# A change to a kernel

A Trainium2 kernel in raw Bass. Each change is traced through the code before it is run; then its result is given, and at the end why.

## The inputs

The reference program's inputs, by name, type and shape:

~~~text
L0_attn_inputs: float32 [8, 512, 256]
L0_attn_W_qkv: float32 [256, 4096]
L0_attn_W_out: float32 [2048, 256]
L0_ffn_alpha: float32 []
L0_ffn_w_gate: float32 [256, 8]
L0_ffn_b_gate: float32 [8]
L0_ffn_W1m: float32 [256, 1024]
L0_ffn_b1m: float32 [1024]
L0_ffn_W2m: float32 [1024, 256]
L0_ffn_b2m: float32 [256]
L0_ffn_W1e: float32 [8, 256, 1024]
L0_ffn_b1e: float32 [8, 1024]
L0_ffn_W2e: float32 [8, 1024, 256]
L0_ffn_b2e: float32 [8, 256]
L1_attn_W_write: float32 [256, 256]
L1_attn_W_read: float32 [256, 256]
L1_attn_decay: float32 [4]
L1_attn_log_alpha: float32 [4]
L1_ffn_g1: float32 [256]
L1_ffn_g2: float32 [256]
L1_ffn_wq: float32 [256, 256]
L1_ffn_wk: float32 [256, 64]
L1_ffn_wv: float32 [256, 64]
L1_ffn_wo: float32 [256, 256]
L1_ffn_gate: float32 [256, 4]
L1_ffn_w1: float32 [4, 256, 768]
L1_ffn_w2: float32 [4, 768, 256]
L1_ffn_w3: float32 [4, 256, 768]
~~~

## The kernel

This version passes the check below. Parts that the changes do not touch are left out, as marked.

~~~python
from contextlib import ExitStack
import concourse.bass as bass
import numpy as np
from concourse import mybir
F32 = mybir.dt.float32
F32R = mybir.dt.float32r
U32 = mybir.dt.uint32
ALU = mybir.AluOpType
ACT = mybir.ActivationFunctionType
AX = mybir.AxisListType
ds = bass.ds
P = 128
B, S, D = 8, 512, 256
# ... lines 14 to 25 left out
    def sem(name):
        held = ctx.enter_context(nc.semaphore(name))
        if spent is not None:
            spent.append(held)
        return held
# ... lines 31 to 36 left out
        sb, ps, sem = hold(ctx, nc, spent)
# ... lines 38 to 144 left out
        sb, ps, sem = hold(ctx, nc, spent)
# ... lines 146 to 215 left out
def network_phase(nc, x_dram, w1_all, w2_all, b1_all, b2_all, ident, rows, coef, xh_dram, xl_dram, acc, x1_dram,
                  spent):
    R = B * NF
    with ExitStack() as ctx:
        sb, ps, sem = hold(ctx, nc)
# ... lines 221 to 259 left out
        def _(sp):
# ... lines 261 to 270 left out
            def load_x(b, par):
                at = b * S
                for to, src in ((xh[par], xh_dram), (xl[par], xl_dram)):
                    sp.dma_start(to[:].bitcast(F32), src[:, :, ds(at, S)]).then_inc(x_loaded[par], 16)
# ... lines 275 to 476 left out
        sb, ps, sem = hold(ctx, nc, spent)
# ... lines 478 to 848 left out
        sb, ps, sem = hold(ctx, nc)
# ... lines 850 to 1098 left out
                    mix(b)
QH = 16
QD = D // QH
KV1 = 4
REP = QH // KV1
VP = 32
STEPS1 = KV1 * REP
PIECES = 3
WIDTH = 2 * S + S // 2
BLOCK_AT = [0, S + P, 2 * S, S]
M_ROW = 3 * QD
PROJ = {"q0": 0, "q1": P, "kk": 2 * P, "v": 3 * P}
PROJ_COLS = 3 * P + KV1 * QD
QUARTER = P // 4
def q_features():
    m, block, half, h, r = np.ix_(range(2), range(2), range(2), range(4), range(QD // 2))
    return (m * P + block * 64 + h * QD + half * (QD // 2) + r).reshape(-1)
def rope_tables():
    inv = (1.0 / 10000.0 ** (np.arange(0, QD, 2, dtype=np.float32) / np.float32(QD))).astype(np.float32)
    angle = (np.arange(S, dtype=np.float32)[:, None] * inv[None, :]).astype(np.float32)
    angle = np.concatenate([angle, angle], -1).T
    cos, sin = np.cos(angle).astype(np.float32), np.sin(angle).astype(np.float32)
    sin[:QD // 2] *= -1.0
    d = q_features()[0:P] % QD
    cos_q, sin_q = cos[d], sin[d]
    cos, sin = np.tile(cos, (P // QD, 1)), np.tile(sin, (P // QD, 1))
    k_table = np.concatenate([cos[:P // 2], sin[:P // 2]])
    return np.ascontiguousarray(np.stack([-0.25 * cos_q, -0.25 * sin_q, k_table], 1).astype(np.float32))
def spread_tables():
    table = np.zeros((P, 2, 4, P), np.float32)
    for n in range(4):
        for r in range(P):
            e, c, d = r // 64, r % 64 // QD, r % QD
            if c < 3:
                first = 64 * ((n // 2 + c // 2) % 2)
                table[first + QUARTER * (d // 8) + 8 * (2 * (n % 2) + e) + d % 8, 0, n, r] = 1.0
                table[(c % 2) * 64 + n * QD + d, 1, n, r] = 1.0
    return table
def attention_phase(nc, w_proj, w_out, g1, ropes, spreads, ident, y, r1, recip_dram):
    with ExitStack() as ctx:
        sb, ps, sem = hold(ctx, nc)
        wp = sb("aa_wp", [P, KT, PROJ_COLS])
        wo = sb("aa_wo", [P, 2, D])
        g1_sb = sb("aa_g1", [P, KT])
        rope = sb("aa_rope", [P, 3, S])
        spread = sb("aa_spread", [P, 2, 4, P], F32R)
        hidden = sb("aa_hidden", [P, S])
        xrT = sb("aa_xrT", [P, KT, S])
        turn1 = sb("aa_turn1", [P, 3, S])
        turn2 = sb("aa_turn2", [P, 3, S])
        xr = turn2[:, 0:2, :].rearrange("p a (i d) -> p (a i) d", d=D)
        ones = turn1[P // 2:P // 2 + QD, 2, :]
        minusT = turn2[P // 2:P // 2 + 2 * REP, 2, :]
        q_parts = sb("aa_q_parts", [P, 2, 2, S], F32R)
        kk = sb("aa_kk", [P, S], F32R)
        v = [sb(f"aa_v{i}", [P, TT, KV1, VP]) for i in range(2)]
        q_all = [sb(f"aa_q{i}", [P, QH // 2, S], F32R) for i in range(2)]
        k_all = [sb(f"aa_k{i}", [P, 2, KV1, S], F32R) for i in range(2)]
        pT = [sb(f"aa_pT{i}", [P, REP, WIDTH]) for i in range(2)]
        o_sb = sb("aa_o", [P, S])
        o_packed = [sb(f"aa_o_packed{i}", [P, S]) for i in range(2)]
        shares = sb("aa_shares", [P, S])
        oT = sb("aa_oT", [P, 2, S])
        nmax = sb("aa_nmax", [P, 2, TT, REP])
        minus = sb("aa_minus", [P, TT, REP, 2], F32R)
        totals = sb("aa_totals", [P, QD])
        recip = sb("aa_recip", [P, QD])
        late = sb("aa_late", [P, P], F32R)
        twice = sb("aa_twice", [P, 2, P], F32R)
        a_ps = [ps(f"aa_a_ps{i}") for i in range(2)]
        b_ps = [ps(f"aa_b_ps{i}") for i in range(3)]
        o_ps = ps("aa_o_ps")
        m_ps = [ps(f"aa_m_ps{i}") for i in range(2)]
        loaded = sem("aa_loaded")
        tables_loaded = sem("aa_tables_loaded")
        consts = sem("aa_consts")
        cleared = sem("aa_cleared")
        ones_placed = sem("aa_ones_placed")
        set_up = sem("aa_set_up")
        xr_made = sem("aa_xr_made")
# ... lines 1179 to 1185 stand in the diff
        scored = sem("aa_scored")
        masked = sem("aa_masked")
        parted = sem("aa_parted")
        placed = sem("aa_placed")
        pieced = sem("aa_pieced")
        exped = sem("aa_exped")
        weighed = sem("aa_weighed")
        o_out = sem("aa_o_out")
        packed = sem("aa_packed")
        totals_in = sem("aa_totals_in")
        inverted = sem("aa_inverted")
        recip_out = sem("aa_recip_out")
        shares_in = sem("aa_shares_in")
        normed = sem("aa_normed")
# ... lines 1200 to 1208 stand in the diff
            at = (s, slot)
            if at in SAME:
                return n, SAME[at]
            if at in NEXT and n + 1 < B:
                return n + 1, NEXT[at]
            if at in BEFORE and n > 0:
                return n - 1, BEFORE[at]
            return None
        ORDER = [(0, name) for name in FIRST]
        for n in range(B):
            for s in range(STEPS1):
                ORDER.extend(job for job in (side_job(n, s, 0), side_job(n, s, 1)) if job)
        ORDER.extend((B - 1, name) for name in ("out0", "out1"))
        PLACE = {job: i for i, job in enumerate(ORDER)}
        BY_ACT = [name[0] in "Mkpqx" and name != "kk" for _, name in ORDER]
        def bank_of(n, name):
            return m_ps[PLACE[n, name] % 2]
        def made_by(n, name):
            return PLACE[n, name] + 1
        def out_by(i):
            return BY_ACT[0:i + 1].count(BY_ACT[i])
        def group_of(n, s):
            return n * KV1 + s // REP
        @block.sync
        def _(sp):
            for to, src in ((g1_sb, g1), (wp, w_proj.rearrange("(k p) n -> p k n", p=P))):
                sp.dma_start(to[:], src).then_inc(loaded, 16)
            sp.dma_start(rope[:], ropes).then_inc(tables_loaded, 16)
            sp.dma_start(pT[1][:].rearrange("p h c -> p (h c)")[:, 0:2 * S], spreads.rearrange("p a b c -> p (a b c)")).then_inc(tables_loaded, 16)
            sp.dma_start(wo[:], w_out).then_inc(tables_loaded, 16)
            sp.wait_ge(consts, 4)
            for i in range(2):
                for e in range(2):
                    at = 64 * e + M_ROW
                    for g in range(KV1):
                        sp.dma_start(k_all[i][at:at + QD, e, g, :].bitcast(F32), ones).then_inc(ones_placed, 16)
            def exchange(n, m):
# ... lines 1246 to 1252 stand in the diff
                for h in range(REP):
                    at = 64 * (h % 2) + M_ROW
                    sp.dma_start(q_all[n % 2][at:at + 2, 2 * g + h // 2, :].bitcast(F32),
                                 minusT[2 * h:2 * h + 2, :]).then_inc(placed, 16)
            def pack(G):
                pair, low = G // 2, 64 * (G % 2)
                sp.wait_ge(o_out, G + 1)
                sp.dma_start(totals[:], o_sb[QD:P:VP, :].rearrange("h (j c) -> h j c", c=QD)).then_inc(totals_in, 16)
                if pair >= 2:
                    sp.wait_ge(normed, pair - 1)
                for h in range(REP):
                    at = low + QD * h
                    sp.dma_start(o_packed[pair % 2][at:at + QD, :], o_sb[VP * h:VP * h + QD, :]).then_inc(packed, 16)
            def spread_out(G):
                pair, low = G // 2, 64 * (G % 2)
                sp.wait_ge(inverted, G + 1)
                sp.dma_start(recip_dram[G % 2].rearrange("h (j c) -> (h j) c", c=QD), recip[:]).then_inc(recip_out, 16)
                sp.wait_ge(recip_out, 16 * (G + 1))
                if pair >= 1:
                    sp.wait_ge(normed, pair)
                sp.dma_start(shares[low:low + 64, :], recip_dram[G % 2].rearrange("(h a) c -> h a c", a=1)
                             .broadcast_to([REP, QD, S])).then_inc(shares_in, 16)
            exchange(0, 0)
            exchange(0, 1)
# ... lines 1277 to 1289 stand in the diff
            sp.wait_ge(ones_placed, 16 * 4 * KV1)
            sp.wait_ge(placed, 16 * REP * GROUPS)
            sp.wait_ge(totals_in, 16 * GROUPS)
            sp.wait_ge(packed, 16 * REP * GROUPS)
            sp.wait_ge(shares_in, 16 * GROUPS)
        @block.gpsimd
        def _(pool):
            pool.memset(hidden[:], 0.0).then_inc(consts, 1)
            pool.wait_ge(consts, 1)
            pool.memset(ones, 0.0).then_inc(consts, 1)
            pool.wait_ge(consts, 2)
            pool.memset(pT[0][:, :, 0:S], 0.0).then_inc(cleared, 1)
            pool.affine_select(out=hidden[:], in_=hidden[:], compare_op=ALU.is_ge, fill=BIG, base=S - P,
                               pattern=[[-1, S]], channel_multiplier=1).then_inc(consts, 1)
            pool.wait_ge(consts, 3)
            pool.memset(ones[0:2, :], 1.0).then_inc(consts, 1)
            pool.wait_ge(consts, 4)
            for i in range(2):
                for e in range(2):
                    pool.wait_ge(cleared, 2 * i + e + 1)
                    other = slice(64 - 64 * e, P - 64 * e)
                    pool.tensor_copy(k_all[i][other, e, :, :], pT[0][other, :, 0:S]).then_inc(cleared, 1)
            pool.wait_ge(cleared, 5)
            def turn_k(n):
                pool.wait_ge(dve_out, out_by(PLACE[n, "kk"]))
                low = slice(0, P // 2)
                pool.tensor_tensor(turn1[low, 2, :], turn1[low, 2, :], turn2[low, 2, :], ALU.add).then_inc(k_turned, 1)
                pool.wait_ge(k_turned, 2 * n + 1)
                pool.tensor_scalar(kk[low, :], turn1[low, 2, :], 1.0, 1.0, ALU.mult, ALU.mult).then_inc(k_turned, 1)
                pool.wait_ge(k_turned, 2 * n + 2)
# ... lines 1320 to 1326 stand in the diff
                pool.tensor_tensor(turn1[:, m, :], turn1[:, m, :], turn2[:, m, :], ALU.add).then_inc(q_turned, 1)
                pool.wait_ge(q_turned, count + 3)
                pool.tensor_scalar(q_parts[low, m, 0, :], turn1[low, m, :], 1.0, 1.0, ALU.mult, ALU.mult).then_inc(q_turned, 1)
                pool.tensor_scalar(q_parts[high, m, 1, :], turn1[high, m, :], 1.0, 1.0, ALU.mult, ALU.mult).then_inc(q_turned, 1)
                pool.wait_ge(q_turned, count + 5)
                pool.tensor_tensor(q_parts[high, m, 0, :], turn1[low, m, :], q_parts[low, m, 0, :].bitcast(F32), ALU.subtract)\
                    .then_inc(q_turned, 1)
                pool.wait_ge(q_turned, count + 6)
                pool.tensor_tensor(q_parts[low, m, 1, :], turn1[high, m, :], q_parts[high, m, 1, :].bitcast(F32), ALU.subtract)\
                    .then_inc(q_turned, 1)
                pool.wait_ge(q_turned, count + 7)
            turn_k(0)
            turn_q(0, 0)
            turn_q(0, 1)
            for n in range(1, B):
                turn_k(n)
                turn_q(n, 0)
                turn_q(n, 1)
        @block.scalar
        def _(act):
            def exps(n, s, piece):
                done = (n * STEPS1 + s) * PIECES + piece
                N = S if piece < 2 else S // 2
                if s % REP == 0 and piece == 0 and group_of(n, s) >= 2:
                    act.wait_ge(weighed, group_of(n, s) - 1)
                act.wait_ge(pieced, done + 1)
                act.activation(pT[group_of(n, s) % 2][:, s % REP, piece * S:piece * S + N], b_ps[done % 3][:, 0:N], ACT.Exp, scale=-1.0)\
                    .then_inc(exped, 1)
            def take_k(n, g):
                act.wait_ge(made, made_by(n, f"k{g}"))
                for e in range(2):
                    row = slice(64 * e, 64 * e + M_ROW)
                    ins = act.activation(k_all[n % 2][row, e, g, :], bank_of(n, f"k{g}")[row, :], ACT.Copy)
                ins.then_inc(act_out, 1)
            def take_q(n, i):
                act.wait_ge(made, made_by(n, f"p{i}"))
                act.activation(q_all[n % 2][:, i, :], bank_of(n, f"p{i}")[:], ACT.Copy).then_inc(act_out, 1)
            def take_x(n, k):
                act.wait_ge(made, made_by(n, f"x{k}"))
                act.activation(xrT[:, k, :], bank_of(n, f"x{k}")[:], ACT.Copy, scale=g1_sb[:, k:k + 1]).then_inc(act_out, 1)
            def take_raw(n, m):
                act.wait_ge(made, made_by(n, f"q{m}"))
                act.activation(turn1[:, m, :], bank_of(n, f"q{m}")[:], ACT.Copy).then_inc(act_out, 1)
            def take_minus(n, g):
                act.wait_ge(made, made_by(n, f"M{g}"))
                if n * KV1 + g > 0:
                    act.wait_ge(placed, 16 * REP * (n * KV1 + g))
                act.activation(minusT, bank_of(n, f"M{g}")[0:2 * REP, :], ACT.Copy).then_inc(act_out, 1)
            def take_o(G):
                act.wait_ge(weighed, G + 1)
                if G > 0:
                    act.wait_ge(packed, 16 * REP * G)
                    act.wait_ge(totals_in, 16 * G)
                act.activation(o_sb[:], o_ps[:], ACT.Copy).then_inc(o_out, 1)
            def take(job):
                if job and job[1][0] == "x":
                    take_x(job[0], int(job[1][1]))
                if job and job[1][0] == "q":
                    take_raw(job[0], int(job[1][1]))
                if job and job[1][0] == "M":
                    take_minus(job[0], int(job[1][1]))
                if job and job[1][0] == "k" and job[1] != "kk":
                    take_k(job[0], int(job[1][1]))
                if job and job[1][0] == "p":
                    take_q(job[0], int(job[1][1]))
            act.wait_ge(loaded, 32)
            for name in FIRST:
                take((0, name))
            late = None
            for n in range(B):
                for s in range(STEPS1):
                    G = group_of(n, s)
                    exps(n, s, 0)
                    take(late)
                    exps(n, s, 1)
                    take(side_job(n, s, 0))
                    exps(n, s, 2)
                    late = side_job(n, s, 1)
                    if s % REP == 2 and G > 0:
                        take_o(G - 1)
            take_o(GROUPS - 1)
        @block.vector
        def _(dve):
            low, high = slice(0, P // 2), slice(P // 2, P)
            def make_xr(n, i):
                if n > 0:
                    dve.wait_ge(q_turned, 14 * (n - 1) + 7 * (i // 2) + 7)
                dve.tensor_scalar(xr[:, i, :], y[:, n * TT + i, :], r1[:, n * TT + i:n * TT + i + 1], None, ALU.mult)\
                    .then_inc(xr_made, 1)
            def take_k(n):
                dve.wait_ge(made, made_by(n, "kk"))
                bank = bank_of(n, "kk")
                dve.tensor_tensor(turn1[low, 2, :], bank[low, :], rope[low, 2, :], ALU.mult)
                dve.tensor_tensor(turn2[low, 2, :], bank[high, :], rope[high, 2, :], ALU.mult).then_inc(dve_out, 1)
# ... lines 1421 to 1424 left out
            def low_k(n):
                dve.wait_ge(k_turned, 2 * n + 2)
                dve.tensor_tensor(kk[high, :], turn1[low, 2, :], kk[low, :].bitcast(F32), ALU.subtract).then_inc(k_low, 1)
            def take_out(n, half):
                dve.wait_ge(made, made_by(n, f"out{half}"))
                at = y[:, n * TT + 2 * half:n * TT + 2 * half + 2, :].rearrange("p i d -> p (i d)")
                dve.tensor_tensor(at, bank_of(n, f"out{half}")[:], at, ALU.add).then_inc(dve_out, 1)
            def mask(G, h, i):
                done = (G * REP + h) * TT + i
                N = (i + 1) * P
                dve.wait_ge(scored, done + 1)
                dve.tensor_tensor_reduce(out=a_ps[i % 2][:, 0:N], in0=a_ps[i % 2][:, 0:N], in1=hidden[:, S - N:S], scale=1.0,
                                         scalar=BIG, op0=ALU.add, op1=ALU.min, accum_out=nmax[:, G % 2, i, h:h + 1])\
                    .then_inc(masked, 1)
            def part(G):
                dve.wait_ge(masked, (G + 1) * REP * TT)
                if G > 0:
                    dve.wait_ge(made, made_by((G - 1) // KV1, f"M{(G - 1) % KV1}"))
                dve.tensor_scalar(minus[:, :, :, 0], nmax[:, G % 2], -1.0, None, ALU.mult).then_inc(parted, 1)
                dve.wait_ge(parted, 2 * G + 1)
                dve.scalar_tensor_tensor(out=minus[:, :, :, 1], in0=nmax[:, G % 2], scalar=-1.0,
                                         in1=minus[:, :, :, 0].bitcast(F32), op0=ALU.mult, op1=ALU.subtract)\
                    .then_inc(parted, 1)
            def invert(G):
                dve.wait_ge(totals_in, 16 * (G + 1))
                if G > 0:
                    dve.wait_ge(recip_out, 16 * G)
                dve.reciprocal(recip[:], totals[:]).then_inc(inverted, 1)
            def norm(pair):
                dve.wait_ge(packed, 32 * REP * (pair + 1))
                dve.wait_ge(shares_in, 32 * (pair + 1))
                if pair >= 2:
                    dve.wait_ge(made, made_by(pair // 2 - 1, "out1"))
                dve.tensor_tensor(oT[:, pair % 2, :], o_packed[pair % 2][:], shares[:], ALU.mult).then_inc(normed, 1)
            def take(job):
                if not job:
                    return
                n, name = job
                if name == "kk":
                    take_k(n)
                if name == "v":
                    take_v(n)
                if name[0:3] == "out":
                    take_out(n, int(name[3]))
            for i in range(TT):
                make_xr(0, i)
            for i in range(2):
                dve.memset(v[i][:], 1.0)
            dve.wait_ge(tables_loaded, 48)
            dve.tensor_copy(spread[:].rearrange("p a b c -> p (a b c)"), pT[1][:].rearrange("p h c -> p (h c)")[:, 0:2 * S]).then_inc(set_up, 1)
            for i in range(2):
                dve.tensor_copy(twice[:, i, :], ident[:]).then_inc(set_up, 1)
            take_k(0)
            low_k(0)
            dve.wait_ge(consts, 4)
            dve.tensor_copy(late[:], hidden[:, S - P:S]).then_inc(set_up, 1)
            for h in range(REP):
                for i in range(TT):
                    mask(0, h, i)
                if h == 0:
                    take((0, "v"))
            part(0)
            for h in range(REP):
                for i in range(TT):
                    mask(1, h, i)
            for i in range(TT):
                make_xr(1, i)
            for n in range(B):
                for s in range(STEPS1):
                    G, h = group_of(n, s), s % REP
                    if h == 0 and G + 1 < GROUPS:
                        part(G + 1)
                    if G + 2 < GROUPS:
                        for i in range(2):
                            mask(G + 2, h, i)
                    take(side_job(n, s, 0))
                    if h == 0 and G > 1:
                        invert(G - 2)
                    if h == 2 and G > 2 and G % 2 == 1:
                        norm((G - 3) // 2)
                    if G + 2 < GROUPS:
# ... lines 1506 to 1515 stand in the diff
            take_out(B - 1, 0)
            take_out(B - 1, 1)
        @block.tensor
        def _(pe):
            def bank_free(n, name):
                i = PLACE[n, name] - 2
                if i >= 0:
                    pe.wait_ge(act_out if BY_ACT[i] else dve_out, out_by(i))
            def turn_x(n, k):
                pe.wait_ge(xr_made, n * TT + TT)
                bank_free(n, f"x{k}")
                for i in range(TT):
                    ins = pe.transpose(bank_of(n, f"x{k}")[:, P * i:P * i + P], xr[:, i, P * k:P * k + P], ident[:])
                ins.then_inc(made, 1)
            def project(n, name):
                if name == "kk":
                    pe.wait_ge(act_out, out_by(PLACE[n, "x1"]))
                bank_free(n, name)
                for k in range(KT):
                    ins = pe.matmul(bank_of(n, name)[:], wp[:, k, PROJ[name]:PROJ[name] + P], xrT[:, k, :],
                                    start=(k == 0), stop=(k == KT - 1))
                ins.then_inc(made, 1)
            def project_v(n):
                bank_free(n, "v")
                W = KV1 * QD
                for i in range(TT):
                    for k in range(KT):
                        ins = pe.matmul(bank_of(n, "v")[:, i * W:i * W + W], xrT[:, k, i * P:i * P + P],
                                        wp[:, k, PROJ["v"]:PROJ["v"] + W], start=(k == 0), stop=(k == KT - 1))
                ins.then_inc(made, 1)
            def spread_k(n, g):
                bank_free(n, f"k{g}")
                pe.wait_ge(k_low, n + 1)
                pe.matmul(bank_of(n, f"k{g}")[:], spread[:, 1, g, :], kk[:], start=True, stop=True).then_inc(made, 1)
            def spread_q(n, i):
                bank_free(n, f"p{i}")
                m, pair_of = divmod(i, 4)
                pe.wait_ge(q_turned, 14 * n + 7 * m + 7)
                pe.matmul(bank_of(n, f"p{i}")[:], spread[:, 0, pair_of, :], q_parts[:, m, pair_of // 2, :], start=True, stop=True)\
                    .then_inc(made, 1)
            def turn_minus(n, g):
                bank_free(n, f"M{g}")
                pe.wait_ge(parted, 2 * (n * KV1 + g) + 2)
                for i in range(TT):
                    ins = pe.transpose(bank_of(n, f"M{g}")[0:2 * REP, i * P:i * P + P],
                                       minus[:, i].rearrange("p h c -> p (h c)").bitcast(F32), ident[:])
                ins.then_inc(made, 1)
            def project_out(n, half):
                pe.wait_ge(normed, 2 * n + 2)
                bank_free(n, f"out{half}")
                for i in range(2):
                    at = (2 * half + i) * P
                    for pair in range(2):
                        ins = pe.matmul(bank_of(n, f"out{half}")[:, i * D:i * D + D], oT[:, pair, at:at + P], wo[:, pair, :],
                                        start=(pair == 0), stop=(pair == 1))
                ins.then_inc(made, 1)
            def score(G, h, i):
                n, g = divmod(G, KV1)
                head = g * REP + h
                N = (i + 1) * P
                done = (G * REP + h) * TT + i
                if h == 0 and i == 0:
                    pe.wait_ge(act_out, out_by(max(PLACE[n, f"k{g}"], PLACE[n, f"p{2 * g}"])))
                if h == 2 and i == 0:
                    pe.wait_ge(act_out, out_by(PLACE[n, f"p{2 * g + 1}"]))
                if done >= 2:
                    pe.wait_ge(masked, done - 1)
                pe.matmul(a_ps[i % 2][:, 0:N], q_all[n % 2][:, head // 2, N - P:N], k_all[n % 2][:, head % 2, g, 0:N],
                          start=True, stop=True).then_inc(scored, 1)
            def piece(n, s, part):
                G, h = group_of(n, s), s % REP
                g, par = G % KV1, n % 2
                head = g * REP + h
                done = (n * STEPS1 + s) * PIECES + part
                if h == 0 and part == 0:
                    pe.wait_ge(placed, 16 * REP * (G + 1))
                if done >= 3:
                    pe.wait_ge(exped, done - 2)
                blocks = (((0, 0),), ((1, P), (3, 0)), ((2, 0),))[part]
                for k, at in blocks:
# ... lines 1596 to 1611 left out
            def side(job):
# ... lines 1613 to 1617 left out
                if name == "kk" or name[0] == "q":
# ... lines 1619 to 1621 left out
                if name[0] == "k" and name != "kk":
# ... lines 1623 to 1632 left out
            for name in ("kk", "q0"):
                side((0, name))
            pe.wait_ge(set_up, 1)
            for name in ("k0", "p0", "p1"):
# ... lines 1637 to 1639 left out
            for h in range(REP):
                for i in range(TT):
                    score(0, h, i)
                for name in (("v",), ("q1",), ("k1",), ("p2", "p3", "M0"))[h]:
                    side((0, name))
            for h in range(REP):
                for i in range(TT):
                    score(1, h, i)
                for name in (("k2",), ("k3", "p4"), ("p5",), ("p6", "p7"))[h]:
# ... lines 1649 to 1711 left out
def routing_phase(nc, g2, gate, tables, ident, y, w1, w3, w2, w13_raw, w2_raw, w_loaded, owner, places, shares, xg, got,
# ... lines 1713 to 1715 left out
    with ExitStack() as ctx:
        sb, ps, sem = hold(ctx, nc)
# ... lines 1718 to 1777 left out
        def _(sp):
# ... lines 1779 to 1782 left out
            for to in (rows_dram, acc_dram):
                sp.dma_start(to[T:T + SPARE].rearrange("(n p) d -> p n d", p=P), blank[:]).then_inc(stored, 16)
# ... lines 1785 to 1976 left out
def expert_phase(nc, w1, w3, w2, g2, w13_raw, w2_raw, w_loaded, ident, y, owner, places, shares, xg, got, rows_dram,
                 acc_dram, x1_dram, s_dram, out_dram):
    with ExitStack() as ctx:
        sb, ps, sem = hold(ctx, nc)
# ... lines 1981 to 2033 left out
        def _(sp):
            def load_sides(b):
                for to, at in zip(sides(b), (s_view[b], x_view[b])):
                    sp.dma_start(to, at).then_inc(side_loaded[b], 16)
# ... lines 2038 to 2315 left out
~~~

## The check

Each version is built for the chip and then run in the instruction-level simulator with its race detector on. The run must end, and the outputs must be finite and agree with the reference within bounds. A version can fail by a data race, a semaphore race, a deadlock, NaN or inf, wrong values, a read of memory that it has not written, or a refusal by the build. The simulator fills memory that was never written with NaN and refuses most reads of bytes that still belong to an earlier tile.

## Change 1, to the kernel above

~~~diff
--- before.py
+++ after.py
@@ -1179,7 +1179,7 @@
         made = sem("aa_made")
         dve_out = sem("aa_dve_out")
         act_out = sem("aa_act_out")
-        exchanged = sem("aa_exchanged")
+        exchanged = [sem(f"aa_exchanged{m}") for m in range(2)]
         q_turned = sem("aa_q_turned")
         k_turned = sem("aa_k_turned")
         k_low = sem("aa_k_low")
@@ -1200,9 +1200,9 @@
         block = ctx.enter_context(nc.Block())
         GROUPS = B * KV1
         FIRST = ["x0", "x1", "kk", "q0", "k0", "p0", "p1", "v", "q1", "k1", "p2", "p3", "M0", "k2", "k3", "p4", "p5", "p6", "p7"]
-        NEXT = {(0, 0): "x0", (0, 1): "x1", (1, 1): "kk", (2, 0): "q0", (4, 0): "k0", (3, 1): "v", (4, 1): "p0", (5, 1): "p1",
-                (6, 0): "k1", (7, 1): "p2", (9, 1): "p3", (10, 0): "q1", (10, 1): "k2", (11, 0): "k3", (12, 1): "p4",
-                (13, 0): "M0", (13, 1): "p5", (14, 0): "p6", (15, 0): "p7"}
+        NEXT = {(0, 0): "x0", (0, 1): "x1", (1, 1): "q0", (2, 0): "kk", (2, 1): "q1", (3, 1): "v", (4, 0): "k0",
+                (6, 1): "p0", (7, 1): "p1", (8, 1): "p2", (9, 1): "k1", (10, 0): "p3", (11, 0): "k2", (12, 0): "p4",
+                (12, 1): "k3", (13, 0): "M0", (13, 1): "p5", (14, 0): "p6", (15, 0): "p7"}
         SAME = {(1, 0): "M1", (5, 0): "M2", (9, 0): "M3"}
         BEFORE = {(7, 0): "out0", (8, 0): "out1"}
         def side_job(n, s, slot):
@@ -1246,7 +1246,7 @@
                 sp.wait_ge(act_out, out_by(PLACE[n, f"q{m}"]))
                 for block in range(4):
                     to, of = QUARTER * block, QUARTER * (block ^ 1)
-                    sp.dma_start(turn2[to:to + QUARTER, m, :], turn1[of:of + QUARTER, m, :]).then_inc(exchanged, 16)
+                    sp.dma_start(turn2[to:to + QUARTER, m, :], turn1[of:of + QUARTER, m, :]).then_inc(exchanged[m], 16)
             def place(G):
                 n, g = divmod(G, KV1)
                 sp.wait_ge(act_out, out_by(PLACE[n, f"M{g}"]))
@@ -1277,13 +1277,16 @@
             place(0)
             place(1)
             exchange(1, 0)
+            exchange(1, 1)
             for G in range(GROUPS):
                 if G + 2 < GROUPS:
                     place(G + 2)
                 n, g = divmod(G + 1, KV1)
-                if g % 2 == 0 and n + 1 < B:
-                    exchange(n + 1, g // 2)
+                if g == 0 and n + 1 < B:
+                    exchange(n + 1, 0)
                 pack(G)
+                if g == 0 and n + 1 < B:
+                    exchange(n + 1, 1)
                 spread_out(G)
             sp.wait_ge(loaded, 32)
             sp.wait_ge(tables_loaded, 48)
@@ -1320,7 +1323,7 @@
             def turn_q(n, m):
                 count = 14 * n + 7 * m
                 low, high = slice(0, P // 2), slice(P // 2, P)
-                pool.wait_ge(exchanged, 64 * (2 * n + m + 1))
+                pool.wait_ge(exchanged[m], 64 * (n + 1))
                 pool.tensor_tensor(turn1[:, m, :], turn1[:, m, :], rope[:, 0, :], ALU.mult).then_inc(q_turned, 1)
                 pool.tensor_tensor(turn2[:, m, :], turn2[:, m, :], rope[:, 1, :], ALU.mult).then_inc(q_turned, 1)
                 pool.wait_ge(q_turned, count + 2)
@@ -1506,10 +1509,10 @@
                         for i in range(2, TT):
                             mask(G + 2, h, i)
                     take(side_job(n, s, 1))
-                    if s == 2 and n + 1 < B:
+                    if s == 3 and n + 1 < B:
                         low_k(n + 1)
-                    if s in (11, 12, 14, 15) and n + 2 < B:
-                        make_xr(n + 2, (11, 12, 14, 15).index(s))
+                    if s in (9, 10, 14, 15) and n + 2 < B:
+                        make_xr(n + 2, (9, 10, 14, 15).index(s))
             invert(GROUPS - 2)
             invert(GROUPS - 1)
             norm(GROUPS // 2 - 1)
~~~

### Trace

1. The diff, hunk by hunk.
 - Hunk 1: `exchanged` becomes a list of two semaphores, one per m, costing one more semaphore.
 - Hunk 2: `NEXT` is reordered. q0 moves to (1,1), kk to (2,0), q1 to (2,1), and the p and k jobs shift. This changes PLACE, the `m_ps` bank parity and the `out_by` and `made_by` counts of jobs behind the reordered slots.
 - Hunk 3: the exchange DMAs increment `exchanged[m]`.
 - Hunk 4: SP issues exchange(1,1) in its prologue. In the loop exchange(n+1,0) comes before `pack(G)` and exchange(n+1,1) after it, both at g == 0.
 - Hunk 5: Pool waits `exchanged[m] >= 64*(n+1)`.
 - Hunk 6: `low_k` moves from s=2 to s=3, and `make_xr(n+2)` i=0,1 move to s=9,10.

2. Is `NEXT` complete and free of clashes? The new names are x0 x1 q0 kk q1 v k0 p0 p1 p2 k1 p3 k2 p4 k3 M0 p5 p6 p7. That is 19, the same set as FIRST. SAME owns (1,0), (5,0), (9,0) and BEFORE owns (7,0), (8,0). No NEXT key is among them, so no job is hidden and every PLACE lookup resolves.

3. Do the consumers run in ORDER? ACT takes `late` (slot 1 of s-1) and then slot 0 of s, which is ORDER. DVE takes slot 0 and then slot 1: kk (2,0), v (3,1), out0, out1. `out_by` counts each engine's own jobs, so the counts match. Nothing is late at the end, since (15,1) is empty.

4. Only kk has the explicit wait `if name == "kk": pe.wait_ge(act_out, out_by(PLACE[n, "x1"]))`, and q0 now precedes kk. Can q0 read `xrT` before ACT wrote it? In the loop ORDER reads x0, x1, M1, q0. `bank_free` for q0 uses PLACE-2, which is x1, a BY_ACT job, so PE waits for exactly out_by(x1). M1 is in SAME and present for every n, so the distance is always 2. For n=0, FIRST keeps kk ahead of q0. The bank wait covers the read.

5. Bank reuse. kk waits for M1 (ACT), q1 for q0 (ACT, taken in s=2), v for kk (DVE), and k0 for q1. Could q1 at (2,1) wait on an ACT take that PE itself holds up? ACT takes q0 after exps(n,2,0). The old table had the same distance: k2 at (10,1) waited for p3 at (9,1). Later, p1 (7,1) waits for p0 (6,1) when n > 0, k1 (9,1) for p2 (8,1), M0 (13,0) for p4 (12,0), and p5 (13,1) for k3 (12,1). Each waits on a job at least one full step earlier. The PE main loop is left out, so only the slot distances are compared.

6. Score operands. Scores of group G+2 run during group G. For (n+1, g=0), s=8 needs k0 (4,0) and p0 (6,1), and s=10 needs p1 (7,1). For g=1, s=12 needs p2 (8,1) and k1 (9,1), and s=14 needs p3 (10,0). For g=2, at s=0 of n+1, k2 (11,0) and p4 (12,0) are ready. For g=3, k3 and p6 are ready. p2 now precedes k1, but `score` takes `max(PLACE k, PLACE p)`, so the later of the two is awaited.

7. `place(G)` writes the M_ROW rows of `q_all` after `take_q` wrote all 128. M0 (13,0) follows p0 and p1. M1 at (1,0) of the next pass follows p2 (8,1) and p3 (10,0). M2 and M3 follow p4 to p7. ACT takes in that order and SP waits on M's `act_out`, so the bias rows are not overwritten by `take_q` of the same n.

8. Semaphore split. Each exchange makes four DMAs of 16, that is 64. For n=0, m=0 the wait is 64; for n=3, m=1 it is 256; for n=7 it is 512. Can exchange(n+1,m) fill the wait of turn_q(n,m)? It waits for q_m(n+1), made after turn_x(n+1). That waits for all four make_xr(n+1), whose last waits for q_turned 14n+14, so Pool has passed both turn_q(n) by then. With the pair now adjacent in flight, a shared semaphore would be ambiguous: the Trainium skill's DMA page warns that two DMAs in flight on one semaphore can pass a wait early. Here each wait takes the full total of its own semaphore, so no partial sum is trusted.

9. `turn1[:, m]` and `turn2[:, m]`. take_raw(n+1,m) overwrites turn1 read by turn_q(n,m); the chain of step 8 orders it. exchange(n+1,m) overwrites xr read by turn_x(n+1); made, act_out and SP order it. `q_parts` is rewritten after q_m(n+1) was made, behind p7(n) on PE, and MATMULs complete in program order. `kk` is rewritten after kk(n+1), behind k3(n).

10. `make_xr(n+2, i)` at s=9,10 with i=0,1 writes xr rows 0,1, which are `turn2[:, 0]`, and waits for q_turned 14(n+1)+7, the end of turn_q(n+1,0). turn_q(n+1,1) touches only column 1. i=2,3 at s=14,15 wait for 14(n+1)+14. The earlier place cannot run ahead of its wait. Is it a deadlock? turn_q(n+1,0) needs kk (s=2) and exchange 0 (s=2), both long before s=9. The last writer is n=5, making xr(7).

11. `low_k(n+1)` at the end of s=3. kk at (2,0) is taken by DVE in s=2, and Pool's turn_k follows on `dve_out`. DVE then takes v (3,1) and runs low_k, which waits for k_turned 2n+4. k0 is at (4,0), and its `k_low` wait is n+2. Nothing low_k needs sits behind k0 in slot order. `turn1[low,2]` is next overwritten by take_k one pass later, after this read.

12. SP order, middle trip n=3, G=11. place(13) needs M1 of n=3 at s=1; exchange(4,0) needs q0 at (1,1), taken by ACT in s=2. pack(11) needs o_out 12, from take_o at the end of s=2. exchange(4,1) needs q1 at (2,1), taken in s=3. spread_out(11) needs inverted 12, at s=4. These waits rise in time. Does main work before s=4 need anything SP holds back? Pieces of group 12 need place(12), sent in trip 10; pieces of group 13 need place(13), already sent. place(14) is needed at s=8 and follows spread_out(11).

13. Prologue and tail. place(1) waits for M1 at (1,0), exchange(1,0) for q0 (1,1), exchange(1,1) for q1 (2,1), taken in s=3 of n=0. place(2), needing M2 (5,0), comes after. take_o does not run in group 0, so pack(0) is not needed yet. At G=27, n=7 and n+1=8, so no exchange is sent; the last is exchange(7,·) at G=23. Pool consumes eight per m, and SP sends eight.

14. The loop order in q0(n+1), q1(n+1) before p0(n+1) is what adds overlap. p0 waits for q_turned 14(n+1)+7 and p4 (12,0) for 14(n+1)+14, and Pool runs turn_k, turn_q 0, turn_q 1 in that order. All sources are sent by s=3.

15. Weighing. No fault was found in the printed lines. The riskiest new access is q0's read of `xrT` ahead of kk, covered by `bank_free` landing on x1. Next is the pair of exchanges in flight, covered by the split semaphores. The remaining doubt is a cycle or a tie in the omitted PE loop. The forecast is a pass.

Verdict before the run: it passes the check (chance of passing: 88 in 100).

### Result

The version passed the check. It also gave the right result on a Trainium2 chip.

## Why change 1 passed

A near version failed with a semaphore race:

~~~text
SemaphoreRace: Pool (I-7049) waits for semaphore $212 aa_exchanged >= 192, which can be met by SP (I-6386) (incremented it to 144), SP (I-6387) (incremented it to 160), SP (I-6388) (incremented it to 176), SP (I-6389) (incremented it to 192) and also by SP (I-6387) (incremented it to 160), SP (I-6388) (incremented it to 176), SP (I-6389) (incremented it to 192), SP (I-6391) (incremented it to 208): on hardware the wait may pass after either.
~~~

From that version to this one:

~~~diff
--- before.py
+++ after.py
@@ -1180,5 +1180,5 @@
         dve_out = sem("aa_dve_out")
         act_out = sem("aa_act_out")
-        exchanged = sem("aa_exchanged")
+        exchanged = [sem(f"aa_exchanged{m}") for m in range(2)]
         q_turned = sem("aa_q_turned")
         k_turned = sem("aa_k_turned")
@@ -1247,5 +1247,5 @@
                 for block in range(4):
                     to, of = QUARTER * block, QUARTER * (block ^ 1)
-                    sp.dma_start(turn2[to:to + QUARTER, m, :], turn1[of:of + QUARTER, m, :]).then_inc(exchanged, 16)
+                    sp.dma_start(turn2[to:to + QUARTER, m, :], turn1[of:of + QUARTER, m, :]).then_inc(exchanged[m], 16)
             def place(G):
                 n, g = divmod(G, KV1)
@@ -1324,5 +1324,5 @@
                 count = 14 * n + 7 * m
                 low, high = slice(0, P // 2), slice(P // 2, P)
-                pool.wait_ge(exchanged, 64 * (2 * n + m + 1))
+                pool.wait_ge(exchanged[m], 64 * (n + 1))
                 pool.tensor_tensor(turn1[:, m, :], turn1[:, m, :], rope[:, 0, :], ALU.mult).then_inc(q_turned, 1)
                 pool.tensor_tensor(turn2[:, m, :], turn2[:, m, :], rope[:, 1, :], ALU.mult).then_inc(q_turned, 1)
~~~

The riskiest change is two exchanges in flight at once. In the passing kernel `q1` stood at `(10, 0)`, behind `p0` at `(4, 1)`. `spread_q` for `p0` waits `q_turned` 14n + 7, so Pool had passed its m = 0 wait before `q1` was made, taken by ACT and exchanged by SP. `FIRST` has the same order.

Now `q1` at `(2, 1)` precedes `p0` at `(6, 1)`, and the prologue issues `exchange(1, 1)` straight after `exchange(1, 0)`. In the near version Pool waited 64·(2·1 + 0 + 1) = 192 on the one semaphore. `exchange(1, 0)` supplies 144 to 192, and the first DMA of `exchange(1, 1)` supplies 208. The message says the latter can meet the wait together with three of the former, so a quarter may not have landed in `turn2[:, 0]`.

`then_inc(exchanged[m], 16)` and `pool.wait_ge(exchanged[m], 64 * (n + 1))` remove that. Only `exchange(n+1, m)` could still interfere. It follows `turn_x(n+1)`, hence the last `make_xr`, which waits for `q_turned` 14n + 14. The deciding rule, from the Trainium skill's page on DMA and from the message, is that DMAs in flight on one semaphore can fill each other's count.

The trace in hindsight. The forecast was right. Step 8 decided it: it named the shared-semaphore ambiguity and ordered the next pass's exchange on the same `m` through `q_turned` 14n + 14. Steps 5 and 15 left the unprinted PE main loop open and compared only slot distances. The pass settles, for the tested program, the doubt about a cycle there, and the separate chip run gave the right result.

To carry over. When a reordered job table lets a second group of DMAs start before the consumer has passed its wait on the first, check whether both groups increment one semaphore. If they are split, check that the next group on each semaphore is still issued only after that wait, or after the increments that the wait counts.
